# A change to a kernel

A Trainium2 kernel in raw Bass. Each change is traced through the code before it is run; then its result is given, and at the end why.

## The inputs

From the reference program:

~~~python
kernel_name = 'mk_sandwich_d1_jaxref_r8_51b853'
_drawn_inputs = setup_inputs
def setup_inputs(seed: int=0):
    np.random.seed(seed)
    _w = jnp.asarray
    def _L0_attn_setup():
        import jax, jax.numpy as jnp
        import numpy as np
        import math
        D_MODEL = 128
        NUM_HEADS = 16
        D_HEAD = D_MODEL // NUM_HEADS
        BATCH = 4
        SEQ = 256
        def _trunc_normal(key, shape, sd):
            return sd * jax.random.truncated_normal(key, -3.0, 3.0, shape, dtype=jnp.float32)
        key = jax.random.key(seed)
        kx, kq, kk, kv, ko = jax.random.split(key, 5)
        sd = (2.0 / (NUM_HEADS * D_HEAD + D_MODEL)) ** 0.5
        x = jax.random.normal(kx, (BATCH, SEQ, D_MODEL), dtype=jnp.float32)
        WQ = _trunc_normal(kq, (NUM_HEADS, D_HEAD, D_MODEL), sd)
        WK = _trunc_normal(kk, (NUM_HEADS, D_HEAD, D_MODEL), sd)
        WV = _trunc_normal(kv, (NUM_HEADS, D_HEAD, D_MODEL), sd)
        WO = _trunc_normal(ko, (NUM_HEADS, D_MODEL, D_HEAD), sd)
        return {'x': x, 'WQ': WQ, 'WK': WK, 'WV': WV, 'WO': WO}
    _L0_attn_in = _L0_attn_setup()
    def _L0_ffn_setup():
        import jax, jax.numpy as jnp
        import numpy as np
        E, D, F = (8, 128, 512)
        B, S = (4, 256)
        def _layernorm(x, g, b, eps=1e-05):
            mu = jnp.mean(x, axis=-1, keepdims=True)
            var = jnp.var(x, axis=-1, keepdims=True)
            return (x - mu) * jax.lax.rsqrt(var + eps) * g + b
        key = jax.random.key(seed)
        ks = jax.random.split(key, 5)
        return {'input_features': jax.random.normal(ks[0], (B, S, D), jnp.float32), 'centroids': jax.random.normal(ks[1], (E, D), jnp.float32) * 0.1, 'ln_g': jnp.ones((E, D), jnp.float32), 'ln_b': jnp.zeros((E, D), jnp.float32), 'w1': jax.random.normal(ks[2], (E, F, D), jnp.float32) * (1.0 / np.sqrt(D).astype(np.float32)), 'b1': jnp.zeros((E, F), jnp.float32), 'w2': jax.random.normal(ks[3], (E, D, F), jnp.float32) * (1.0 / np.sqrt(F).astype(np.float32)), 'b2': jnp.zeros((E, D), jnp.float32)}
    _L0_ffn_in = _L0_ffn_setup()
    _d = {'L0_attn_x': _L0_attn_in['x'], 'L0_attn_WQ': _L0_attn_in['WQ'], 'L0_attn_WK': _L0_attn_in['WK'], 'L0_attn_WV': _L0_attn_in['WV'], 'L0_attn_WO': _L0_attn_in['WO'], 'L0_ffn_centroids': _L0_ffn_in['centroids'], 'L0_ffn_ln_g': _L0_ffn_in['ln_g'], 'L0_ffn_ln_b': _L0_ffn_in['ln_b'], 'L0_ffn_w1': _L0_ffn_in['w1'], 'L0_ffn_b1': _L0_ffn_in['b1'], 'L0_ffn_w2': _L0_ffn_in['w2'], 'L0_ffn_b2': _L0_ffn_in['b2']}
    _x0 = _d['L0_attn_x']
    _d['L0_attn_x'] = jax.random.normal(jax.random.fold_in(jax.random.key(seed), 1), (16, 256, 128), dtype=_x0.dtype)
    del _x0
    return _d
def setup_inputs(seed=0):
    import zlib
    import numpy as np
    out = dict(_drawn_inputs(seed))
    spreads = {'L0_ffn_ln_g': (1.0, 0.2),
     'L0_ffn_ln_b': (0.0, 0.368),
     'L0_ffn_b1': (0.0, 0.375),
     'L0_ffn_b2': (0.0, 0.271)}
    factors = {}
    for name, (base, spread) in spreads.items():
        noise = np.random.default_rng([zlib.crc32(name.encode()), seed]).standard_normal(out[name].shape)
        drawn = base * np.exp(spread * noise) if base else spread * noise
        out[name] = jnp.asarray(drawn.astype(out[name].dtype))
    for name, factor in factors.items():
        out[name] = (out[name] * factor).astype(out[name].dtype)
    return out
~~~

## The kernel

This version passes the check below. Parts that the changes do not touch are left out, as marked.

~~~python
from contextlib import ExitStack
import numpy as np
import concourse.bass as bass
from concourse import mybir
ALU = mybir.AluOpType
ACT = mybir.ActivationFunctionType
AX_X = mybir.AxisListType.X
F32 = mybir.dt.float32
BF16 = mybir.dt.bfloat16
I32 = mybir.dt.int32
U32 = mybir.dt.uint32
P = 128
EPS = 1e-5
NEG = -1e30
class Nth:
    def __init__(self, k):
        self.k = k
    def plus(self, n):
        return Nth(self.k + n)
    def times(self, a, b=0):
        return a * self.k + b
# ... lines 22 to 27 left out
    def pick(self, table, width=1, step=1, b=0):
        at = self.times(step, b)
        return table[:, at:at + width]
def sandwich_kernel(nc, x, attn_w, w1x, w2t, b2, cent_t, out):
    B, SEQ, D = x.shape
    NH = 16
    DH = D // NH
    E = w1x.shape[0]
    F = w2t.shape[1] // E
    NT = B * SEQ // P
# ... lines 38 to 43 left out
    TOK, GATE, EPSV, BIAS, RSTD, GAIN = range(D, D + 6)
# ... lines 45 to 57 left out
    with ExitStack() as ctx:
# ... lines 59 to 72 left out
        before = sb("before", [P, P])
        beforeb = sb("beforeb", [P, P], BF16)
        ones = sb("ones", [P, P])
        onesb = sb("onesb", [P, P], BF16)
# ... lines 77 to 112 left out
        centc = sb("centc", [P, E])
        fT = sb("fT", [P, 2, P])
        aff = sb("aff", [P, NT, E])
# ... lines 116 to 124 left out
        hot = sb("hot", [P, NT, E], BF16)
        run = sb("run", [P, NT + 1, E], BF16)
        run0 = sb("run0", [P, E])
        rank = sb("rank", [P, NT, E])
# ... lines 129 to 141 left out
        def carve(table, *shapes):
            flat = table[:].rearrange("p a b c d -> p (a b c d)" if len(table.shape) == 5 else
                                      "p a b c -> p (a b c)" if len(table.shape) == 4 else "p a b -> p (a b)")
            at, views = 0, []
            for shape in shapes:
                n = int(np.prod(shape))
                view = flat[:, at:at + n]
# ... lines 149 to 153 left out
                at += n
            return views
        xs = x_all[:, 0:XR]
        nh, nT, hs, zb, zf, zn, zo = carve(vaug, (2, D), (2, P), (2, FC, P), (2, D), (ZR, D), (2, D), (OR, D))
        stz = sb("stz", [P, 2, 6])
        mvz = sb("mvz", [P, ZR, 2])
        vez = sb("vez", [P, ZR])
        rsz = sb("rsz", [P, ZR])
        nbz = sb("nbz", [P, ZR])
        S = ps("S", [P, 2, 512])
        ST0 = ps("ST0", [P, 4, SEQ])
        ST1 = ps("ST1", [P, 4, P])
        O = ps("O", [P, 2, SEQ])
        MA = ps("MA", [P, 512])
        MB = ps("MB", [P, 512])
        names = ("w_attn w_cent w_ffn x_in x_next x_rest qzero kone ids_r consts pmem vmem vones "
# ... lines 170 to 176 stand in the diff
        qk_w = [sem(f"qk_w{p}") for p in range(RING)]
        aug_in = [sem(f"aug_in{p}") for p in range(RING)]
        sh_in = [sem(f"sh_in{h}") for h in (0, 1)]
        scat = [sem(f"scat{p}") for p in range(RING)]
        w1_in = [sem(f"w1_in{p}") for p in range(WR)]
        xs_in = [sem(f"xs_in{p}") for p in range(XR)]
        out_s = [sem(f"out_s{p}") for p in range(OR)]
        STATS = [(0, 2), (2, 2 * RING), (2 * RING, 4 * RING), (4 * RING, NT // 2 + 2 * RING), (NT // 2 + 2 * RING, NT)]
        block = ctx.enter_context(nc.Block())
        LAST = B - 1
        def x_row(b, t):
            return x_all[:, b.times(2, t), 0:D]
        def x_field(b, n, width=1):
            field = x_all[:, b.times(2):b.times(2) + 2, n:n + width]
# ... lines 191 to 206 left out
        def tile(t, stage):
            n = t.plus(stage)
# ... lines 209 to 211 left out
        def load(engine, table, lo, hi, top):
            _, values = nc.values_load_multi_w_load_instructions(
                table[0:1, lo:hi], engines=[engine], min_val=0, max_val=top,
                skip_runtime_bounds_check_because="whole numbers of at least 0, clamped from above where they are made")
# ... lines 216 to 218 left out
        def at(i, stage):
            b = i.plus(stage)
            return b if 0 <= b.k <= LAST else None
# ... lines 222 to 225 left out
        def _(sp):
# ... lines 227 to 250 left out
            def shift(b, half):
                p = b.slot(RING)
                sp.wait_ge(s["sh_d"], b.times(2, half + 1))
                if b.follows(RING):
                    sp.wait_ge(s["st1_r"], b.times(NG, -NG * (RING - 1)))
                sp.dma_start(qaug[SHIFT:P, p, 8 * half:8 * half + 8].rearrange("c h (q t) -> c (h q) t", t=P),
                             nmT[:, p, half]).then_inc(sh_in[half], 16)
            parts_out(Nth(0))
            sp.wait_ge(s["qzero"], 1)
            sp.wait_ge(s["kone"], 1)
            parts_in(Nth(0))
            parts_out(Nth(1))
            sp.wait_ge(s["qzero"], 3)
            sp.wait_ge(s["kone"], 3)
            parts_in(Nth(1))
# ... lines 266 to 275 stand in the diff
                    parts_out(b)
                if i.k <= UB or B + 1 - E + UB < i.k <= B:
                    e = i.k if i.k <= UB else i.k - (B + 1 - E)
                    sp.dma_start(w2_tab[:, e * FC * D:(e + 1) * FC * D], w2t[:, e * FC * D:(e + 1) * FC * D])\
                        .then_inc(s["w_ffn"], 16)
                if i.k == 0:
                    sp.dma_start(cent[:, :], cent_t).then_inc(s["w_cent"], 16)
                    sp.dma_start(b2_tab[:, :], b2.rearrange("(o e) d -> o (e d)", o=1).to_broadcast([P, E * D]))\
                        .then_inc(s["w_ffn"], 16)
            iterations(sp, step)
            sp.wait_ge(s["ends_d"], 1)
            pad(sp, mybir.EngineType.SP, 0, E // 2)
            w1_of, row_of = {}, {}
            def w1_next(t):
# ... lines 290 to 298 left out
            def rows_in(t):
# ... lines 300 to 303 left out
                if t.follows(XR):
                    gone = t.plus(-XR)
# ... lines 306 to 313 left out
            sp.wait_ge(s["blank"], 16)
# ... lines 315 to 326 left out
        def _(pool):
# ... lines 328 to 357 left out
            def power(b, n):
                pool.wait_ge(s["ln_ve"], b.times(2, n + 1))
                if n == 0:
                    ins = g.tensor_tensor(rs_y[:, :], ve_y[:, :], mhalf[:, 0:2], op=ALU.pow)
                else:
                    ins = g.tensor_tensor(x_field(b, RSTD, 2), ve_x2[:, :, :],
                                          mhalf[:, 0:4].rearrange("p (t n) -> p t n", n=2), op=ALU.pow)
                ins.then_inc(s["ln_rs"], 1)
            def scatter(b, t):
                p = b.slot(RING)
                if t == 0:
                    pool.wait_ge(s["ln_sh"], b.times(1, 1))
                    pool.wait_ge(s["al_d"], b.times(1, 1))
                    pool.wait_ge(s["pos_d"], b.times(1, 1))
                g.indirect_dma_start(out=xs_dram, out_offset=bass.IndirectOffsetOnAxis(ap=b.pick(pos, 1, 2, t).bitcast(U32), axis=0),
                                     in_=x_all[:, b.times(2, t), :], in_offset=None).then_inc(scat[p], 16)
# ... lines 374 to 390 left out
            for table, by, base in ((down, -1, E), (steps, P, 0), (slots, 1, 0), (starts, CAP, -BASE), (run0, CAP // P, -P)):
                g.iota(table[:, :], [[by, table.shape[-1]]], base=base, channel_multiplier=0,
                       allow_small_or_imprecise_dtypes=True).then_inc(s["consts"], 1)
            pool.wait_ge(s["consts"], 11)
            for table, by in ((run[:, 0], run0), (beforeb, before), (onesb, ones)):
                g.tensor_copy(table[:, :], by[:, :]).then_inc(s["consts"], 1)
            pool.wait_ge(s["ids_r"], 3)
            g.iota(fill[:, TOK:TOK + 1].bitcast(I32), [[0, 1]], base=NT * P, channel_multiplier=1).then_inc(s["ids_r"], 1)
            g.memset(fill[:, EPSV:EPSV + 1], 1.0).then_inc(s["ids_r"], 1)
            pool.wait_ge(s["ids_r"], 5)
            g.indirect_dma_start(out=xs_dram, out_offset=bass.IndirectOffsetOnAxis(ap=fill_at[:, 0:1].bitcast(U32), axis=0),
                                 in_=fill[:, :], in_offset=None).then_inc(s["blank"], 16)
            low(Nth(2))
            def step(i):
# ... lines 405 to 423 stand in the diff
                    power_x(i.k + 3)
            iterations(pool, step)
            def leave(t):
                p, q = t.slot(OR), t.slot(XR)
                pool.wait_ge(s["zo_d"], t.times(1, 1))
                g.indirect_dma_start(out=out.rearrange("b t d -> (b t) d"),
                                     out_offset=bass.IndirectOffsetOnAxis(ap=xs[:, q, TOK:TOK + 1].bitcast(U32), axis=0),
                                     in_=zo[:, p, :], in_offset=None, bounds_check=NT * P - 1, oob_is_err=False)\
                    .then_inc(out_s[p], 16)
            def power_z(t):
                p = t.slot(ZR)
                pool.wait_ge(s["ve_z"], t.times(1, 1))
                if t.follows(ZR):
# ... lines 437 to 445 left out
        def _(act):
            a = nc.scalar
            def xnT_out(b):
# ... lines 449 to 452 left out
                a.activation(xnT[:, p], MA[:, 0:SEQ], ACT.Copy).then_inc(s["xnT_d"], 1)
            def high(b):
# ... lines 455 to 458 left out
                a.activation(part(p, 0), MB[:, :].rearrange("p (s t) -> p s t", s=2), ACT.Copy).then_inc(s["hi_d"], 1)
            def middle(b):
                p = b.slot(RING)
                act.wait_ge(s["r1_d"], b.times(1, 1))
                a.activation(part(p, 1), res1[:, :, :], ACT.Copy).then_inc(s["mid_d"], 1)
            def shift_out(b, half):
# ... lines 465 to 468 left out
                a.activation(nmT[:, p, half], (MA, MB)[half][:, 0:P // 2].bitcast(BF16)[0:32, 0:P], ACT.Copy).then_inc(s["sh_d"], 1)
            def v_out(b):
                p = b.slot(RING)
                act.wait_ge(s["v_r"], b.times(1, 1))
                if b.follows(RING):
                    act.wait_ge(s["pv"], b.times(NG, NG * (1 - RING)))
                else:
                    act.wait_ge(s["vones"], p + 1)
                src = MB[:, 0:SEQ].rearrange("p (g o j d) -> p g o j d", o=2, j=4, d=DH)
                for odd in (0, 1):
                    last = a.activation(vgroups(p)[:, :, odd, :, 16 * odd:16 * odd + DH], src[:, :, odd], ACT.Copy)
                last.then_inc(s["v_d"], 1)
# ... lines 481 to 488 left out
            def o_out(i):
                act.wait_ge(s["pv"], i.times(NG, NG))
                if i.follows(1):
                    act.wait_ge(s["otr_r"], i.times(1))
                a.activation(oT[:, :, :], O[:, :, :], ACT.Copy).then_inc(s["o_ev"], 1)
            def onT_out(i):
                act.wait_ge(s["onT_r"], i.times(1, 1))
                if i.follows(1):
                    act.wait_ge(s["y_r"], i.times(1))
                a.activation(onT[:, :], MA[:, 0:SEQ], ACT.Copy).then_inc(s["onT_d"], 1)
            def y_out(i):
                act.wait_ge(s["y_r"], i.times(1, 1))
                if i.follows(RING):
                    act.wait_ge(s["x2_d"], i.times(1, 1 - RING))
                a.activation(yb[:, i.slot(RING)], MA[:, 0:SEQ].rearrange("p (t d) -> p t d", t=2), ACT.Copy).then_inc(s["y_d"], 1)
# ... lines 504 to 518 stand in the diff
            def normalise_x(b):
                n = next(n for n, (lo, hi) in enumerate(STATS) if lo <= 2 * b.k < hi)
                act.wait_ge(s["nb_x"], n - 1)
                act.wait_ge(s["xnT_r"], b.times(1, 1 - RING))
                for t in (0, 1):
                    src = x_row(b, t)
                    last = a.activation(xn[:, b.slot(RING), t], src, ACT.Identity, scale=b.pick(rsx, 1, 2, t),
                                        bias=b.pick(nbx, 1, 2, t))
                last.then_inc(s["xn_r"], 1)
            for n in (0, 1):
                xnT_out(Nth(n))
                high(Nth(n))
                middle(Nth(n))
                if n == 0:
                    v_out(Nth(n))
            xnT_out(Nth(2))
            shift_out(Nth(0), 0)
            high(Nth(2))
            middle(Nth(2))
            normalise_x(Nth(RING))
            def step(i):
                t, new, nxt, old, l2, ln, last = (at(i, n) for n in (0, 3, 1, -1, -2, -3, -4))
                if t:
                    exp_near(t, 0)
                if l2:
                    y_out(l2)
                if t:
                    exp_far(t, 0)
# ... lines 547 to 558 stand in the diff
                    exp_far(t, 1)
                    exp_near(t, 2)
                if nxt:
                    shift_out(nxt, 0)
                if new:
                    high(new)
                if t:
# ... lines 566 to 581 stand in the diff
            act.wait_ge(s["ends_d"], 1)
            pad(act, mybir.EngineType.Activation, E // 2, E)
            def normalise(t):
                q = t.slot(XR)
                act.wait_ge(xs_in[q], t.turns(XR, 16, 16))
                if t.follows(2):
                    act.wait_ge(s["xsT_r"], t.times(1, -1))
                a.activation(nh[:, t.slot(2)], xs[:, q, 0:D], ACT.Identity, scale=xs[:, q, GAIN:GAIN + 1],
                             bias=xs[:, q, BIAS:BIAS + 1]).then_inc(s["nh_d"], 1)
            def apply(t):
                p, z = t.slot(2), t.slot(ZR)
                act.wait_ge(s["nb_z"], t.times(1, 1))
                if t.follows(2):
                    act.wait_ge(s["zo_d"], t.times(1, -1))
# ... lines 596 to 625 left out
        def _(pe):
            mm = nc.tensor.matmul
            m_free = [[], []]
            def take_m(k):
                for name, value in m_free[k]:
                    pe.wait_ge(s[name], value)
            def transpose_x(b):
                take_m(0)
# ... lines 634 to 637 left out
                m_free[0] = [("xnT_d", b.times(1, 1))]
            def project_qk(b):
                take_m(1)
                pe.wait_ge(s["xnT_d"], b.times(1, 1))
                for w in (0, 1):
                    last = mm(MB[:, w * SEQ:(w + 1) * SEQ], wat[:, w], xnT[:, b.slot(RING)], start=True, stop=True)
                last.then_inc(s["qk_r"], 1)
                m_free[1] = [("hi_d", b.times(1, 1)), ("r1_d", b.times(1, 1))]
            def project_v(b):
                take_m(1)
                for t in (0, 1):
                    last = mm(MB[:, t * P:(t + 1) * P], xnT[:, b.slot(RING), t * P:(t + 1) * P], wat[:, 2],
                              start=True, stop=True)
                last.then_inc(s["v_r"], 1)
                m_free[1] = [("v_d", b.times(1, 1))]
            def transpose_shift(b, half):
                take_m(half)
                pe.wait_ge(s["nm_d"], b.times(2, half + 1))
                nc.tensor.transpose((MA, MB)[half][:, 0:P // 2].bitcast(BF16)[0:32, 0:P],
                                    nmp[:, b.slot(RING), half].rearrange("p c r -> p (c r)"), identb[:, :]).then_inc(s["shT_r"], 1)
                m_free[half] = [("sh_d", b.times(2, half + 1))]
            def scores_by_query(b, gr, u):
# ... lines 660 to 667 left out
                if u == 0:
                    mm(bank, identb[:, :], causal[:, :, :], start=True, stop=False)
                    for j in range(4):
                        h = 4 * gr + j
                        last = mm(bank[:, j * P:(j + 1) * P], q[:, h, 0:P], k[:, h, 0:P], start=False, stop=(j == 3))
                else:
                    mm(bank.rearrange("p (j c n) -> p j c n", j=2, c=2)[:, :, 1], identb[:, :], causal[:, 0:2],
                       start=True, stop=False)
                    for j in range(2):
                        h = 4 * gr + 2 * (u - 1) + j
                        for kb in (0, 1):
                            last = mm(bank[:, j * SEQ + kb * P:j * SEQ + (kb + 1) * P], q[:, h, P:SEQ],
                                      k[:, h, kb * P:(kb + 1) * P], start=False, stop=(j == 1 and kb == 1))
                last.then_inc(s["s_r"], 1)
            def scores_near(i, gr):
# ... lines 683 to 687 left out
                for j in range(4):
                    h = 4 * gr + j
                    last = mm(ST0[:, j], kaug[:, p, h, 0:P], qaug[:, p, h], start=True, stop=True)
                last.then_inc(s["st0_r"], 1)
            def scores_far(i, gr):
# ... lines 693 to 695 left out
                for j in range(4):
                    h = 4 * gr + j
                    last = mm(ST1[:, j], kaug[:, p, h, P:SEQ], qaug[:, p, h, P:SEQ], start=True, stop=True)
                last.then_inc(s["st1_r"], 1)
            def weigh_values(i, gr):
# ... lines 701 to 706 left out
                for j in range(4):
                    mm(O[32 * j:32 * j + 32, gr // 2, :], vaug[:, p, 0, 4 * gr + j], p0[:, odd, j],
                       start=not odd, stop=False)
                pe.wait_ge(s["sel1"], i.times(NG, gr + 1))
                for j in range(4):
                    last = mm(O[32 * j:32 * j + 32, gr // 2, P:SEQ], vaug[:, p, 1, 4 * gr + j], p1[:, odd, j],
                              start=False, stop=bool(odd))
                last.then_inc(s["pv"], 1)
            def transpose_o(i):
                take_m(1)
                pe.wait_ge(s["o_ev"], i.times(1, 1))
                for qb in (0, 1):
                    for half in (0, 1):
                        at = 2 * qb + half
                        last = nc.tensor.transpose(MB[:, at * P:(at + 1) * P], oT[:, half, qb * P:(qb + 1) * P], ident[:, :])
                last.then_inc(s["otr_r"], 1)
                m_free[1] = [("on_d", i.times(1, 1))]
            def transpose_on(i):
                take_m(0)
# ... lines 726 to 729 left out
                m_free[0] = [("onT_d", i.times(1, 1))]
            def project_o(i):
                take_m(0)
                if i.k == 0:
                    pe.wait_ge(s["wo_d"], 1)
                for qb in (0, 1):
                    last = mm(MA[:, qb * P:(qb + 1) * P], onT[:, qb * P:(qb + 1) * P], wo[:, :], start=True, stop=True)
                last.then_inc(s["y_r"], 1)
                m_free[0] = [("y_d", i.times(1, 1))]
            def transpose_f(i):
                take_m(0)
                pe.wait_ge(s["x2_d"], i.times(1, 1))
                for t in (0, 1):
                    last = nc.tensor.transpose(MA[:, t * P:(t + 1) * P], x_row(i, t), ident[:, :])
                last.then_inc(s["fT_r"], 1)
                m_free[0] = [("fT_d", i.times(1, 1))]
            def centroid_sums():
                take_m(1)
# ... lines 748 to 766 stand in the diff
                transpose_x(Nth(n))
                project_qk(Nth(n))
                if n == 0:
                    project_v(Nth(n))
            transpose_x(Nth(2))
            pe.wait_ge(s["consts"], 6)
            for gr in range(NG):
                for u in range(3):
                    scores_by_query(Nth(0), gr, u)
                if gr == 1:
                    transpose_shift(Nth(0), 0)
                if gr == 2:
                    project_qk(Nth(2))
            def step(i):
                t, new, nxt, old, l2, ln, last = (at(i, n) for n in (0, 3, 1, -1, -2, -3, -4))
                for gr in range(NG):
                    if t:
                        scores_near(t, gr)
                    if nxt:
                        scores_by_query(nxt, gr, 0)
                    if gr == 0 and l2:
# ... lines 788 to 801 stand in the diff
                        transpose_x(new)
                    if nxt:
                        scores_by_query(nxt, gr, 1)
                    if gr == 0 and t:
                        transpose_shift(t, 1)
# ... lines 807 to 819 stand in the diff
            take_m(0)
            mm(MA[:, 0:E], onesb[:, :], run[:, NT], start=True, stop=True).then_inc(s["total_r"], 1)
            pe.wait_ge(s["rt"], 1)
            pe.wait_ge(s["w_ffn"], 16 * (E + 1))
            kept = {}
            def enter(t):
                p = t.slot(2)
                pe.wait_ge(s["nh_d"], t.times(1, 1))
                if t.follows(2):
                    pe.wait_ge(s["nT_d"], t.times(1, -1))
                nc.tensor.transpose((MA, ST1[:, 0])[p][:, 0:P], nh[:, p], ident[:, :]).then_inc(s["xsT_r"], 1)
            def up(t):
                p = t.slot(2)
                pe.wait_ge(w1_in[t.slot(WR)], t.turns(WR, 16, 16))
                pe.wait_ge(s["nT_d"], t.times(1, 1))
                for c in range(FC):
                    if t.follows(2) and c in (0, NA):
                        pe.wait_ge(s["hd_d" if c else "ha_d"], t.times(1, -1))
                    last = mm(hidden(p, c), w1s[:, t.slot(WR), c * P:(c + 1) * P], nT[:, p], start=True, stop=True)
                    if c in (NA - 1, FC - 1):
                        last.then_inc(s["h_r"], 1)
            def down_(t):
# ... lines 842 to 846 left out
                for c in range(FC):
                    if c == NA:
                        pe.wait_ge(s["hd_d"], t.times(1, 1))
                    last = mm((O[:, 0], MB)[p][:, 0:D], hs[:, p, c], w2_tab[:, bass.ds(e * (FC * D) + c * D, D)],
# ... lines 851 to 863 left out
        def _(dve):
# ... lines 865 to 868 left out
            def x_stats(n, k=None):
# ... lines 870 to 872 left out
                for t in range(lo, hi):
                    ins = v.bn_stats(stx[:, t], x_all[:, t, 0:D])
                    if t == STATS[n][1] - 1:
                        ins.then_inc(s["st_x"], 1)
# ... lines 877 to 893 left out
            def normalise_x(b):
                p = b.slot(RING)
                for t in (0, 1):
                    src = x_row(b, t)
                    last = v.tensor_scalar(xn[:, p, t], src, b.pick(mvx, 1, 2, t)[:, :, 0], b.pick(rsx, 1, 2, t),
                                           ALU.subtract, ALU.mult)
                last.then_inc(s["xn_r"], 1)
            def residue(b):
                dve.wait_ge(s["hi_d"], b.times(1, 1))
                if b.follows(1):
                    dve.wait_ge(s["parts_d"], b.times(1))
                v.tensor_tensor(res1[:, :, :], MB[:, :].rearrange("p (s t) -> p s t", s=2), part(b.slot(RING), 0),
                                ALU.subtract).then_inc(s["r1_d"], 1)
# ... lines 907 to 916 left out
            def maxima_and_stats(i, b, gr, u):
                maxima(b, gr, u)
                if i.k < 2:
                    x_stats(i.k + 3, 3 * gr + u)
# ... lines 921 to 929 left out
            def divide(i):
                mo = MB[:, :].rearrange("p (h n) -> p h n", n=16)
# ... lines 932 to 938 left out
            def centre_wo(n):
                if n == 0:
                    v.bn_stats(st_wo[:, :], wat[:, 3]).then_inc(s["wo_st"], 1)
                if n == 1:
                    dve.wait_ge(s["wo_st"], 1)
                    v.bn_aggr(mv_wo[:, :], st_wo[:, :]).then_inc(s["wo_ag"], 1)
                if n == 2:
                    dve.wait_ge(s["wo_ag"], 1)
                    v.tensor_scalar(wo[:, :], wat[:, 3], mv_wo[:, 0:1], None, ALU.subtract).then_inc(s["wo_d"], 1)
            def centre_centroids():
                dve.wait_ge(s["cm_r"], 1)
                v.scalar_tensor_tensor(out=centc[:, :], in0=MB[:, 0:E], scalar=-1.0 / D, in1=cent[:, :],
                                       op0=ALU.mult, op1=ALU.add).then_inc(s["cm_d"], 1)
# ... lines 952 to 957 left out
            def ln_stats(b, n):
                dve.wait_ge(s[("y_d", "x2_d")[n]], b.times(1, 1))
                for t in (0, 1):
                    last = v.bn_stats(st_ln[:, n, t], ln_src(b, n)(t))
                last.then_inc(s["ln_st"], 1)
            def ln_aggregate(b, n):
                dve.wait_ge(s["ln_st"], b.times(2, n + 1))
# ... lines 965 to 968 left out
                last.then_inc(s["ln_ag"], 1)
            def ln_variance(b, n):
                dve.wait_ge(s["ln_ag"], b.times(2, n + 1))
                var = moments(b, n)[:, :, 1]
                if n == 0:
                    last = v.tensor_scalar_add(ve_y[:, :], var, EPS)
                else:
                    v.tensor_scalar(x_field(b, EPSV), var, EPS, EPS * EPS, ALU.mult, ALU.add)
                    v.tensor_scalar_add(ve_x2[:, :, 0], var, EPS)
                    last = v.tensor_scalar(ve_x2[:, :, 1], var, 1.0 + EPS, EPS * EPS, ALU.mult, ALU.add)
                last.then_inc(s["ln_ve"], 1)
            def add_y(b):
                p = b.slot(RING)
                dve.wait_ge(s["ln_rs"], b.times(2, 1))
                for t in (0, 1):
                    last = v.scalar_tensor_tensor(out=x_row(b, t), in0=yb[:, p, t], scalar=rs_y[:, t:t + 1],
                                                  in1=x_row(b, t), op0=ALU.mult, op1=ALU.add)
# ... lines 986 to 992 stand in the diff
                if n == 1:
                    for t in (0, 1):
                        last = v.scalar_tensor_tensor(
                            out=b.pick(hotk, 1, 2, t).rearrange("p o e -> p (o e)"),
                            in0=b.pick(aff, 1, 2, t).rearrange("p o e -> p (o e)"),
                            scalar=b.pick(amax, 1, 2, t), in1=down[:, :], op0=ALU.is_equal, op1=ALU.mult)
                if n == 2:
                    last = v.tensor_reduce(b.pick(key, 2, 2), b.pick(hotk, 2, 2), op=ALU.max, axis=AX_X)
                if n == 3:
                    last = v.tensor_tensor(b.pick(hot, 2, 2), down[:, :].unsqueeze(1).to_broadcast([P, 2, E]),
                                           b.pick(key, 2, 2).unsqueeze(2).to_broadcast([P, 2, E]), ALU.is_equal)
                last.then_inc(s["chosen"], 1)
            def count(b, t):
                if t == 0:
                    dve.wait_ge(s["chosen"], b.times(4, 4))
                if t or b.follows(1):
                    dve.wait_ge(s["run_d"], b.times(2, t))
                v.tensor_tensor(b.pick(run, 1, 2, t + 1), b.pick(run, 1, 2, t), b.pick(hot, 1, 2, t), ALU.add)\
                    .then_inc(s["run_d"], 1)
            def scale_max(b):
                dve.wait_ge(s["chosen"], b.times(4, 1))
                dve.wait_ge(s["ln_rs"], b.times(2, 2))
                v.tensor_tensor(b.pick(amaxr, 2, 2), b.pick(amax, 2, 2), x_field(b, RSTD),
                                ALU.mult).then_inc(s["am_d"], 1)
            def alphas(b, n):
                if n == 0:
                    dve.wait_ge(s["ex_d"], b.times(1, 1))
                    v.scalar_tensor_tensor(out=b.pick(eneg, 2, 2), in0=b.pick(eneg, 2, 2), scalar=1.0,
                                           in1=x_field(b, RSTD), op0=ALU.add, op1=ALU.mult)\
                        .then_inc(s["al_p"], 1)
                else:
                    dve.wait_ge(s["al_p"], b.times(1, 1))
                    v.reciprocal(x_field(b, GATE), b.pick(eneg, 2, 2)).then_inc(s["al_d"], 1)
            def ln_shift(b):
                dve.wait_ge(s["ln_rs"], b.times(2, 2))
                v.scalar_tensor_tensor(out=x_field(b, BIAS), in0=moments(b, 1)[:, :, 0], scalar=-1.0, in1=x_field(b, GAIN),
# ... lines 1029 to 1035 stand in the diff
                    dve.wait_ge(s["pw_d"], b.times(1, 1))
                    v.tensor_reduce(b.pick(posf, 2, 2), b.pick(posw, 2, 2), op=ALU.add, axis=AX_X).then_inc(s["pf_d"], 1)
                if n == 2:
                    dve.wait_ge(s["pf_d"], b.times(1, 1))
                    v.tensor_scalar(b.pick(pos, 2, 2), b.pick(posf, 2, 2), float(BASE), None, ALU.add).then_inc(s["pos_d"], 1)
            dve.wait_ge(s["rs_x"], 1)
            normalise_x(Nth(0))
            dve.wait_ge(s["x_next"], 16)
            x_stats(1)
            x_variance(1)
            v.memset(vaug[:, 0], 0.0).then_inc(s["vmem"], 1)
            dve.wait_ge(s["vmem"], 1)
            ones_of_values(0)
            dve.wait_ge(s["rs_x"], 2)
            normalise_x(Nth(1))
            residue(Nth(0))
            v.memset(qaug[:, 1].bitcast(F32), 0.0).then_inc(s["qzero"], 1)
            v.memset(qaug[:, 2].bitcast(F32), 0.0).then_inc(s["qzero"], 1)
            residue(Nth(1))
# ... lines 1055 to 1063 left out
            for gr in range(NG):
# ... lines 1065 to 1068 left out
                if gr == 2:
                    residue(Nth(2))
            x_bias(2)
            def step(i):
                new, nxt, old = at(i, 3), at(i, 1), at(i, -1)
                l2, l3, l4 = at(i, -2), at(i, -3), at(i, -4)
                if nxt:
                    maxima_and_stats(i, nxt, 0, 0)
                    maxima_and_stats(i, nxt, 0, 1)
                if l2:
                    ln_stats(l2, 0)
                if nxt:
                    maxima_and_stats(i, nxt, 0, 2)
                if i.k in (1, 2):
                    x_bias(i.k + 2)
                if l2:
# ... lines 1085 to 1151 stand in the diff
                if i.k < 2:
                    x_variance(i.k + 3)
            iterations(dve, step)
            chain = [0]
            def link(ins):
                chain[0] += 1
                ins.then_inc(s["tl"], 1)
                dve.wait_ge(s["tl"], chain[0])
            dve.wait_ge(s["total_r"], 1)
            v.tensor_scalar(ends[:, :], MA[:, 0:E], float(BASE), None, ALU.add).then_inc(s["ends_d"], 1)
            link(v.tensor_tensor(cnt[:, :], MA[:, 0:E], starts[:, :], ALU.subtract))
            link(v.tensor_tensor(above[:, :, :], cnt[:, :].unsqueeze(2).to_broadcast([P, E, NT]),
                                 steps[:, :].unsqueeze(1).to_broadcast([P, E, NT]), ALU.is_gt))
            link(v.tensor_reduce(ntile[:, 0], above[:, :, :], op=ALU.add, axis=AX_X))
# ... lines 1166 to 1192 left out
            def add_bias(t):
# ... lines 1194 to 1196 left out
                v.tensor_tensor(zb[:, p], (O[:, 0], MB)[p][:, 0:D], b2_tab[:, bass.ds(e * D, D)], ALU.add).then_inc(s["zb_d"], 1)
# ... lines 1198 to 1245 left out
def kernel(L0_attn_x, L0_attn_WQ, L0_attn_WK, L0_attn_WV, L0_attn_WO, L0_ffn_centroids, L0_ffn_ln_g, L0_ffn_ln_b,
# ... lines 1247 to 1262 left out
    ins, args = {}, {}
    for name, value in arrays.items():
        value = np.ascontiguousarray(value)
        ins[f"in_{name}"] = value
        args[name] = nc.dram_tensor(f"in_{name}", value.shape, mybir.dt.from_np(value.dtype), kind="ExternalInput").ap()
    out = nc.dram_tensor("out_x", tuple(L0_attn_x.shape), F32, kind="ExternalOutput").ap()
    sandwich_kernel(nc, out=out, **args)
    return run_bass_kernel_spmd(nc, [ins], core_ids=[0]).results[0]["out_x"]
~~~

## The check

Each version is built for the chip and then run in the instruction-level simulator with its race detector on. The run must end, and the outputs must be finite and agree with the reference within bounds. A version can fail by a data race, a semaphore race, a deadlock, NaN or inf, wrong values, a read of memory that it has not written, or a refusal by the build. The simulator fills memory that was never written with NaN and refuses most reads of bytes that still belong to an earlier tile.

## Change 1, to the kernel above

~~~diff
--- before.py
+++ after.py
@@ -170,7 +170,7 @@
                  "st_x agg_x ve_x rs_x nb_x xn_r xnT_r xnT_d qk_r hi_d r1_d mid_d parts_d "
                  "v_r v_d s_r red nm_hi nm_d shT_r sh_d st0_r st1_r exp0 exp1 sel0 sel1 pv o_ev "
                  "otr_r rden_d on_d onT_r onT_d y_r y_d "
-                 "ln_st ln_ag ln_ve ln_rs x2_d fT_r wo_st wo_ag wo_d cm_r cm_d am_d fT_d ar_r ar_d blank "
+                 "ln_st ln_ag ln_ve ln_rs x2_d fT_r wo_st wo_ag wo_d cm_r cm_d am_d fT_d af_r af_d rk_r rk_d blank "
                  "ln_sh chosen ex_d al_p al_d run_d pw_d pf_d pos_d total_r tl ends_d rt pads "
                  "nh_d xsT_r nT_d h_r ha_d hd_d z_r zb_d zf_d st_z agg_z ve_z rs_z nb_z zn_d zo_d").split()
         s = {n: sem(n) for n in names}
@@ -266,10 +266,10 @@
             shift(Nth(0), 0)
             parts_out(Nth(2))
             def step(i):
+                if b := at(i, 0):
+                    shift(b, 1)
                 if b := at(i, 2):
                     parts_in(b)
-                if b := at(i, 0):
-                    shift(b, 1)
                 if b := at(i, 1):
                     shift(b, 0)
                 if b := at(i, 3):
@@ -405,19 +405,20 @@
                 t, new, ln, last = at(i, 0), at(i, 3), at(i, -2), at(i, -4)
                 if t:
                     select(t, 0)
+                if last:
+                    scatter(last, 0)
+                if t:
                     select(t, 1)
+                if last:
+                    scatter(last, 1)
                 if ln:
                     power(ln, 0)
                 if t:
                     select(t, 2)
-                if last:
-                    scatter(last, 0)
                 if new:
                     low(new)
                 if t:
                     select(t, 3)
-                if last:
-                    scatter(last, 1)
                 if ln:
                     power(ln, 1)
                 if i.k < 2:
@@ -504,15 +505,14 @@
             def fT_out(i):
                 act.wait_ge(s["fT_r"], i.times(1, 1))
                 if i.follows(1):
-                    act.wait_ge(s["ar_r"], i.times(1))
+                    act.wait_ge(s["af_r"], i.times(1))
                 a.activation(fT[:, :, :], MA[:, 0:SEQ].rearrange("p (t n) -> p t n", t=2), ACT.Copy).then_inc(s["fT_d"], 1)
-            def affinities_and_ranks_out(n, ln, last):
-                act.wait_ge(s["ar_r"], n.times(1, 1))
-                if ln:
-                    ins = a.activation(ln.pick(aff, 2, 2), MB[:, 0:2 * E].rearrange("p (t e) -> p t e", e=E), ACT.Copy)
-                if last:
-                    ins = a.activation(last.pick(rank, 2, 2), MB[:, 2 * E:4 * E].rearrange("p (t e) -> p t e", e=E), ACT.Copy)
-                ins.then_inc(s["ar_d"], 1)
+            def affinities_out(i):
+                act.wait_ge(s["af_r"], i.times(1, 1))
+                a.activation(i.pick(aff, 2, 2), MB[:, 0:2 * E].rearrange("p (t e) -> p t e", e=E), ACT.Copy).then_inc(s["af_d"], 1)
+            def ranks_out(i):
+                act.wait_ge(s["rk_r"], i.times(1, 1))
+                a.activation(i.pick(rank, 2, 2), MB[:, 0:2 * E].rearrange("p (t e) -> p t e", e=E), ACT.Copy).then_inc(s["rk_d"], 1)
             def exp_negative(i):
                 act.wait_ge(s["am_d"], i.times(1, 1))
                 a.activation(i.pick(eneg, 2, 2), i.pick(amaxr, 2, 2), ACT.Exp, scale=-1.0).then_inc(s["ex_d"], 1)
@@ -547,12 +547,10 @@
                     shift_out(t, 1)
                 if old:
                     o_out(old)
-                if ln:
-                    fT_out(ln)
                 if t:
                     exp_near(t, 1)
-                if ln or last:
-                    affinities_and_ranks_out(i.plus(-3), ln, last)
+                if ln:
+                    affinities_out(ln)
                 if new:
                     xnT_out(new)
                 if t:
@@ -566,16 +564,20 @@
                     exp_far(t, 2)
                 if new:
                     middle(new)
+                if ln:
+                    exp_negative(ln)
                 if t:
                     exp_near(t, 3)
                 if old:
                     onT_out(old)
-                if nxt:
-                    v_out(nxt)
+                if ln:
+                    ranks_out(ln)
                 if t:
                     exp_far(t, 3)
-                if ln:
-                    exp_negative(ln)
+                if l2:
+                    fT_out(l2)
+                if nxt:
+                    v_out(nxt)
                 if b := at(i, 4):
                     normalise_x(b)
             iterations(act, step)
@@ -748,19 +750,20 @@
                 pe.wait_ge(s["w_cent"], 16)
                 mm(MB[:, 0:E], ones[:, :], cent[:, :], start=True, stop=True).then_inc(s["cm_r"], 1)
                 m_free[1] = [("cm_d", 1)]
-            def affinities_and_ranks(n, ln, last):
+            def affinities(i):
                 take_m(1)
-                if ln:
-                    pe.wait_ge(s["fT_d"], ln.times(1, 1))
-                    for t in (0, 1):
-                        ins = mm(MB[:, t * E:(t + 1) * E], fT[:, t], centc[:, :], start=True, stop=True)
-                if last:
-                    pe.wait_ge(s["run_d"], last.times(2, 2))
-                    rank_m = MB[:, 2 * E:4 * E].rearrange("p (t e) -> p t e", e=E)
-                    mm(rank_m, beforeb[:, :], last.pick(hot, 2, 2), start=True, stop=False)
-                    ins = mm(rank_m, onesb[:, :], last.pick(run, 2, 2), start=False, stop=True)
-                ins.then_inc(s["ar_r"], 1)
-                m_free[1] = [("ar_d", n.times(1, 1))]
+                pe.wait_ge(s["fT_d"], i.times(1, 1))
+                for t in (0, 1):
+                    last = mm(MB[:, t * E:(t + 1) * E], fT[:, t], centc[:, :], start=True, stop=True)
+                last.then_inc(s["af_r"], 1)
+                m_free[1] = [("af_d", i.times(1, 1))]
+            def ranks(i):
+                take_m(1)
+                pe.wait_ge(s["run_d"], i.times(2, 2))
+                rank_m = MB[:, 0:2 * E].rearrange("p (t e) -> p t e", e=E)
+                mm(rank_m, beforeb[:, :], i.pick(hot, 2, 2), start=True, stop=False)
+                mm(rank_m, onesb[:, :], i.pick(run, 2, 2), start=False, stop=True).then_inc(s["rk_r"], 1)
+                m_free[1] = [("rk_d", i.times(1, 1))]
             pe.wait_ge(s["consts"], 2)
             pe.wait_ge(s["w_attn"], 16)
             for n in (0, 1):
@@ -788,14 +791,14 @@
                         project_o(l2)
                     if gr == 1 and i.k == 1:
                         centroid_sums()
-                    if gr == 1 and (ln or last):
-                        affinities_and_ranks(i.plus(-3), ln, last)
                     if gr == 2 and nxt:
                         transpose_shift(nxt, 0)
                     if gr == 2 and new:
                         project_qk(new)
                     if gr == 3 and old:
                         transpose_on(old)
+                    if gr == 3 and ln:
+                        ranks(ln)
                     if t:
                         scores_far(t, gr)
                     if gr == 1 and new:
@@ -807,13 +810,15 @@
                     if gr == 0 and old:
                         weigh_values(old, 3)
                     if gr == 0 and ln:
-                        transpose_f(ln)
+                        affinities(ln)
                     if gr > 0 and t:
                         weigh_values(t, gr - 1)
                     if gr == 1 and old:
                         transpose_o(old)
                     if nxt:
                         scores_by_query(nxt, gr, 2)
+                    if gr == 3 and l2:
+                        transpose_f(l2)
                     if gr == 3 and nxt:
                         project_v(nxt)
             iterations(pe, step)
@@ -986,7 +991,7 @@
                 last.then_inc(s["x2_d"], 1)
             def choose(b, n):
                 if n == 0:
-                    dve.wait_ge(s["ar_d"], b.times(1, 1))
+                    dve.wait_ge(s["af_d"], b.times(1, 1))
                     v.tensor_reduce(b.pick(amax, 2, 2), b.pick(aff, 2, 2), op=ALU.max, axis=AX_X).then_inc(s["chosen"], 1)
                     return
                 dve.wait_ge(s["chosen"], b.times(4, n))
@@ -1029,7 +1034,7 @@
                                        op0=ALU.mult, op1=ALU.mult).then_inc(s["ln_sh"], 1)
             def place(b, n):
                 if n == 0:
-                    dve.wait_ge(s["ar_d"], b.times(1, 2))
+                    dve.wait_ge(s["rk_d"], b.times(1, 1))
                     v.tensor_tensor(b.pick(posw, 2, 2), b.pick(rank, 2, 2), b.pick(hot, 2, 2),
                                     ALU.mult).then_inc(s["pw_d"], 1)
                 if n == 1:
@@ -1085,67 +1090,66 @@
                     ln_aggregate(l2, 0)
                 if nxt:
                     maxima_and_stats(i, nxt, 1, 0)
-                if l4:
-                    alphas(l4, 0)
-                if nxt:
-                    maxima_and_stats(i, nxt, 1, 1)
                 if l2:
                     ln_variance(l2, 0)
-                if l4:
-                    alphas(l4, 1)
+                if l3:
+                    choose(l3, 0)
+                if nxt:
+                    maxima_and_stats(i, nxt, 1, 1)
                 if i.k == 1:
                     centre_centroids()
+                if l3:
+                    choose(l3, 1)
                 if nxt:
                     maxima_and_stats(i, nxt, 1, 2)
-                if l4:
-                    place(l4, 0)
+                if l3:
+                    choose(l3, 2)
+                    scale_max(l3)
                 if nxt:
                     shift_parts(nxt, 0)
                 if old:
                     divide(old)
+                if l3:
+                    choose(l3, 3)
                 if nxt:
                     maxima_and_stats(i, nxt, 2, 0)
-                if l4:
-                    place(l4, 1)
-                if l3:
-                    choose(l3, 0)
                 if l2:
                     add_y(l2)
-                if l4:
-                    place(l4, 2)
+                if l3:
+                    count(l3, 0)
                 if nxt:
                     maxima_and_stats(i, nxt, 2, 1)
+                if l3:
+                    count(l3, 1)
+                    ln_shift(l3)
                 if l2:
                     ln_stats(l2, 1)
-                if l3:
-                    choose(l3, 1)
-                    ln_shift(l3)
+                if nxt:
+                    maxima_and_stats(i, nxt, 2, 2)
                 if l2:
                     ln_aggregate(l2, 1)
-                if nxt:
-                    maxima_and_stats(i, nxt, 2, 2)
                 if l3:
-                    scale_max(l3)
+                    alphas(l3, 0)
+                if new:
+                    residue(new)
                 if l2:
                     ln_variance(l2, 1)
-                if new:
-                    residue(new)
+                if l3:
+                    alphas(l3, 1)
                 if nxt:
                     maxima_and_stats(i, nxt, 3, 0)
-                if l3:
-                    choose(l3, 2)
                 if nxt:
                     maxima_and_stats(i, nxt, 3, 1)
                 if l3:
-                    choose(l3, 3)
+                    place(l3, 0)
                 if nxt:
                     maxima_and_stats(i, nxt, 3, 2)
                 if l3:
-                    count(l3, 0)
+                    place(l3, 1)
                 if nxt:
                     shift_parts(nxt, 1)
                 if l3:
-                    count(l3, 1)
+                    place(l3, 2)
                 if i.k == 0:
                     for n in range(3):
                         centre_wo(n)
~~~

### Trace

1. The hunks in order.
 - Names: `ar_r ar_d` become `af_r af_d rk_r rk_d`.
 - SP step: `shift(b, 1)` moves ahead of `parts_in(b)` (qaug, `sh_d`, `sh_in`).
 - Pool step: `scatter(last, 0)` and `scatter(last, 1)` move up behind `select(t, 0)` and `select(t, 1)` (x_all, xs_dram, `ln_sh`, `al_d`, `pos_d`, `scat`).
 - ACT helpers: the joint copy splits into `affinities_out` and `ranks_out`, both from MB[:, 0:2E]; `fT_out` waits `af_r`.
 - ACT step: `fT_out` serves l2 near the end, `affinities_out(ln)` follows `exp_near(t, 1)`, `exp_negative(ln)` follows `middle(new)`, `ranks_out(ln)` follows `onT_out(old)`, and `v_out(nxt)` becomes later.
 - PE helpers: the joint matmul block splits into `affinities` and `ranks`, each with its own `take_m(1)`.
 - PE step: `affinities(ln)` in gr 0, `ranks(ln)` in gr 3, `transpose_f(l2)` in gr 3.
 - DVE helpers: `choose` waits `af_d`, `place` waits `rk_d`.
 - DVE step: the routing chain is reordered, and `alphas` and `place` move from l4 to l3.

2. Stage numbers. `B` is 16, so `LAST` is 15. In ACT and PE, t=i, new=i+3, nxt=i+1, old=i-1, l2=i-2, ln=i-3. In DVE, l3=i-3. In Pool, ln means i-2 and last means i-4. The first step in which the i-3 stage exists is i=3, with batch 0, and there new is batch 6. Steps 0 to 2 run none of the affinity, rank or alpha work.

3. Does the new semaphore arithmetic hold? `affinities_out` raises `af_d` once per batch, so `b.times(1, 1)` is 1 for batch 0. `ranks_out` raises `rk_d` likewise, and `place` waits 1 for batch 0. The old wait `b.times(1, 2)` allowed for one combined copy per step. Both new counts match their single producers.

4. Does fT stay ordered? At step 2, `transpose_f(0)` on PE waits `x2_d` for 1 and `fT_out(0)` fills fT. At step 3 `affinities(0)` waits `fT_d` for 1. `fT_out(1)`, also in step 3, waits `af_r` for 1, hence for the reader of the old fT. Both directions close.

5. Does `project_o` lose its wait for onT? It contains only `take_m(0)` and, for batch 0, `wo_d`. The entry left by `transpose_on(old)` is `("onT_d", i.times(1, 1))`, and it is now consumed by `transpose_f(l2)`, which also begins with `take_m(0)` on the same PE queue. At step 2, `transpose_f(0)` therefore passes `onT_d` 2 before step 3's `project_o(1)`. At step 1 no l2 exists, and the entry survives to `project_o(0)`. That wait is kept in both cases.

6. MB order on PE within step 3: `transpose_shift(t, 1)`, `affinities(0)`, `transpose_o(2)`, `project_qk(6)`, `ranks(0)`, `project_v(4)`. Each begins with `take_m(1)` and records its reader's semaphore. `project_qk` records both `hi_d` 7 and `r1_d` 7, so `ranks(0)` cannot overwrite MB before `residue(6)` has read it. The bank is safe from overlap, but this makes gr 3 depend on `residue(6)`.

7. DVE, step 3, up to that point. `choose(0, 0)` waits `af_d` 1, raised by ACT's `affinities_out(0)` after `exp_near(t, 1)`. Can that be met? `affinities(0)` runs in PE gr 0 with fT from step 2, so nothing printed makes it depend on a later DVE instruction of this step. `scale_max(0)` waits `chosen` 1 and `ln_rs` 2. Pool's `power(ln, 1)` for batch 0 ran in Pool step 2, since Pool's ln is i-2. It raises `am_d` to 1. The chain reaches `count(0, 1)` and `ln_shift(0)`.

8. The next stretch of the DVE step reads, in order: `ln_aggregate(l2, 1)`, `alphas(l3, 0)`, `residue(new)`, `ln_variance(l2, 1)`, `alphas(l3, 1)`. For l3 = batch 0, `alphas` with n=0 has `dve.wait_ge(s["ex_d"], b.times(1, 1))`, which is `ex_d` at least 1. The printed producer of `ex_d` is `exp_negative`, whose activation ends `.then_inc(s["ex_d"], 1)`.

9. Where is `exp_negative(0)` on ACT? The step reads `high(new)`, then after a t block ending in `exp_far(t, 2)`, `middle(new)`, then the added `exp_negative(ln)`, then `exp_near(t, 3)`. Before the change it stood after `v_out(nxt)` at the end of the step, and its reader `alphas` worked on l4, one step later.

10. What does `middle(new)` wait for? `act.wait_ge(s["r1_d"], b.times(1, 1))`, which for batch 6 is `r1_d` at least 7. The producer is `residue`, ending in `.then_inc(s["r1_d"], 1)`. Its calls before step 3 are batches 0, 1 and 2 in the prologue and 3, 4 and 5 in steps 0 to 2, so the count is 6. The seventh increment must come from `residue(6)` in DVE step 3.

11. Question: can either side get past? DVE stands at `alphas(0, 0)` with `ex_d` at 0 and has `residue(6)` behind it. ACT stands at `middle(6)` with `r1_d` at 6 and has `exp_negative(0)` behind it. Engine waits sit in each engine's own instruction stream; the Trainium skill's page "Trainium Architecture — The Big Picture" gives every engine its own program counter, with engines synchronising only through semaphores. VectorE and ScalarE are strict FIFO by the skill's "TensorE: Matmul & The Clock Gate". Neither wait can be skipped, and no third engine raises `ex_d` or `r1_d` in printed lines. The circle is closed: `alphas` → `exp_negative` → `middle` → `residue` → `alphas`.

12. Could the old order have had the same circle? The old DVE ran `alphas(l4, 0)` early in the step, for the batch whose `exp_negative` was issued in ACT's preceding step. Its `residue(new)` waited on `hi_d` and `parts_d` only. ACT's `middle` met `residue` without needing a later ACT instruction. The circle comes from moving `alphas` to l3 ahead of `residue(new)`.

13. Remaining places. Pool's `scatter(last, 0)` at step 4 wants `ln_sh`, `al_d` and `pos_d` of batch 0, all issued by DVE in step 3; that order is sound by itself, but those instructions are never reached. SP's swap puts `shift(i, 1)`, which waits `sh_d`, before `parts_in(i+2)`; `shift_out(t, 1)` is issued by ACT before `exp_near(t, 1)`, so no circle appears there in printed lines. `rank` and `aff` are picked per batch, so no slot is reused. Operands are legal: `rank_m` occupies MB columns 0:2E, 16 fp32 columns within one bank, and ScalarE reads PSUM.

14. Weighing. Steps 0 to 2 show no fault. At step 3 the circle between DVE and ACT depends on no timing: it arises on every schedule, before any rank, scatter or output of the routed part. The stall should spread to PE, whose `ranks(0)` waits `r1_d` 7 through `take_m(1)`. The forecast is a deadlock.

Verdict before the run: it deadlocks (chance of passing: 3 in 100).

### Result

The version deadlocked.

~~~text
DeadlockException: Deadlock detected!
simulate(): machine quiescent with 8 timeline(s) still parked — deadlock:
  Core 0: DVE waits for ACT, ACT waits for DVE.
  Core 0: DVE is stuck at I-8677 (TensorScalarPtr, kernel.py:1025): ex_d (Sem169) is 0 and must be >= 1. ACT I-2094 (Activation, kernel.py:518) would add 1, but comes 1 instruction after I-2092, where ACT is stuck; 15 more instructions would add to it.
  Core 0: ACT is stuck at I-2092 (Activation, kernel.py:464): r1_d (Sem123) is 6 and must be >= 7. DVE I-8680 (TensorTensor, kernel.py:910) would add 1, but comes 2 instructions after I-8677, where DVE is stuck; 9 more instructions would add to it.
  Core 0: PE is stuck at I-4206 (EventSemaphore, just before kernel.py:764): r1_d (Sem123) is 6 and must be >= 7. DVE I-8680 (TensorTensor, kernel.py:910) would add 1, but comes 2 instructions after I-8677, where DVE is stuck; 9 more instructions would add to it.
  Core 0: SP is stuck at I-147 (EventSemaphore, just before kernel.py:237): parts_d (Sem125) is 6 and must be >= 7. PL I-1199 (TensorTensor, kernel.py:348) would add 1, but comes 1 instruction after I-1198, where PL is stuck; 9 more instructions would add to it.
  Core 0: PL is stuck at I-1198 (EventSemaphore, just before kernel.py:348): mid_d (Sem124) is 6 and must be >= 7. ACT I-2092 (Activation, kernel.py:464) would add 1, but ACT is stuck at it; 9 more instructions would add to it.
~~~

## Trying a fix

Step 11 found this circle. DVE I-8677 is `alphas(0, 0)` with `ex_d` 0 of 1; ACT I-2092 is `middle(6)` with `r1_d` 6 of 7. Moving `residue(new)` ahead of `alphas(l3, 0)` supplies the seventh increment and keeps the one-step-earlier routing.

~~~diff
--- before.py
+++ after.py
@@ -1129,8 +1129,8 @@
                 if l2:
                     ln_aggregate(l2, 1)
+                if new:
+                    residue(new)
                 if l3:
                     alphas(l3, 0)
-                if new:
-                    residue(new)
                 if l2:
                     ln_variance(l2, 1)
~~~

`residue(6)` needs `hi_d` 7 and `parts_d` 6; `high(6)` precedes `middle(6)`, and `low(5)` belongs to step 2. Then `middle(6)` and `exp_negative(0)` can run, and `alphas(0, 0)` follows. `ranks(0)` and `low(6)` are released too. No count or storage changes. The remaining risk is a second circle around `place` or `scatter`, or a race in the first routed steps; the printed waits show neither. Chance of passing: 89 in 100.

The patched version passed the check.

The run confirms that the circle is gone and that no further fault shows in the simulator; the patched version was not run on a chip. The patch cures the fault, as the seventh `r1_d` no longer stands behind the `ex_d` wait. It gives up only the place of `alphas(l3, 0)` ahead of `residue(new)`. From the code, putting `alphas(l3, 0)` just before `alphas(l3, 1)` would also do, untested.

## Why change 1 failed

The deciding rule, from the code and the message, is that each engine meets its waits in its own order. The skill's architecture page gives each engine its own stream, joined only by semaphores, so a chip would hang too (not run). Before the change, `alphas(l4, 0)` read the `ex_d` of a batch whose `exp_negative` stood one ACT step earlier, so `residue(new)` never stood behind an `exp_negative` of the same step.

The trace in hindsight. The forecast of a deadlock was right, and steps 8 to 11 decided it. Step 14's spread to PE is borne out too: the message places PE's wait in `ranks(0)`. One statement in step 13 is false: "those instructions are never reached", said of the producers of `ln_sh`, `al_d` and `pos_d`. `ln_shift(0)`, which raises `ln_sh`, stands before `alphas(l3, 0)` and is reached, as step 7 itself has it; `alphas(l3, 1)` and `place(l3, 2)` are the ones not reached. The pass of the patched version settles, for the simulator only, the doubts on fT, MB and the moved scatters. No step leaned on a left-out line for the finding.

To carry over. When a consumer is moved from a later pipeline step into the step of its producer, list the waits that its producer's engine meets before the increment, follow each to the instruction that satisfies it, and check that no such chain, over two or more engines, leads to an instruction that stands behind the moved consumer.
